# Masked multi-head attention, int8-quantised linear layer and residual addition

A Trainium2 kernel in Tile, and a series of changes to it. Each change is traced through the code, then its result is given.

The kernel runs 512 steps: eight key chunks for each of 64 halves, where a group is four heads of one batch and has two query halves, after a lead-in from step -19. In a step `scores` fills two `ps_s` tiles on PE, ScalarE writes their Exp to an "e" tile, Pool adds them into `sums`, and `product` multiplies the previous step's tile by the values into `ps_av`; `maxima` finds row maxima one half and one step ahead. The projections, transposes, denominators and linear layer are spread over the 16 slots of a group and share one PSUM slot through `bank`. Closures in `later` are flushed near the end of their step and those in `next_step` in the following one. `tc.manual_schedule` keeps PE, DVE, Activation and Pool in written order, while tracked dependencies and slot releases order the engines and DMAs against each other.

## The reference

~~~python
import numpy as np
import jax
import jax.numpy as jnp
def _softmax(x, axis=-1):
    return jax.nn.softmax(x, axis=axis)
def _gelu(x):
    return jax.nn.gelu(x, approximate=True)
def _silu(x):
    return jax.nn.silu(x)
def _sigmoid(x):
    return jax.nn.sigmoid(x)
def _layernorm(x, axis=-1, eps=1e-05):
    m = jnp.mean(x, axis=axis, keepdims=True)
    v = jnp.var(x, axis=axis, keepdims=True)
    return (x - m) / jnp.sqrt(v + eps)
def _scatter_add(tgt, idx, src, axis=0):
    return tgt.at[idx].add(src)
def _segment_sum(src, seg, n):
    return jax.ops.segment_sum(src, seg, n)
kernel_name = 'mk_adaln_ffn_d1_seqx_r2_d1fd78'
def setup_inputs(seed: int=0):
    np.random.seed(seed)
    _w = jnp.asarray
    def _rec_inputs():
        import jax
        import jax.numpy as jnp
        _rk = jax.random.key(seed)
        x = 7.22e-05 + 1 * jax.random.normal(jax.random.fold_in(_rk, 1), (8, 512, 1024), jnp.float32)
        _lenS = 512 - jax.random.randint(jax.random.fold_in(_rk, 7), (8,), 0, max(1, 512 // 4) + 1, jnp.int32)
        _lenS2 = 512 - jax.random.randint(jax.random.fold_in(_rk, 8), (8,), 0, max(1, 512 // 4) + 1, jnp.int32)
        cond_2048 = jax.random.bernoulli(jax.random.fold_in(_rk, 11), 0.8975, (8, 1024)).astype(jnp.float32)
        return (x, cond_2048)
    x, cond_2048 = _rec_inputs()
    def _L0_cond_setup():
        import jax, jax.numpy as jnp
        import numpy as np
        import math
        D_MODEL = 512
        NUM_HEAD = 16
        NEG_INF = -1e+30
        key = jax.random.key(seed)
        k_x, k_m, k_q, k_k, k_v = jax.random.split(key, 5)
        B, C, T = (4, D_MODEL, 1024)
        x = jax.random.normal(k_x, (B, C, T), dtype=jnp.float32)
        mask = (jax.random.uniform(k_m, (B, T)) < 0.9).astype(jnp.float32)
        limit = math.sqrt(6.0 / (C + C))
        Wq = jax.random.uniform(k_q, (C, C), minval=-limit, maxval=limit, dtype=jnp.float32)
        Wk = jax.random.uniform(k_k, (C, C), minval=-limit, maxval=limit, dtype=jnp.float32)
        Wv = jax.random.uniform(k_v, (C, C), minval=-limit, maxval=limit, dtype=jnp.float32)
        b = jnp.zeros((1,), dtype=jnp.float32)
        return {'x': x, 'mask': mask, 'Wq': Wq, 'Wk': Wk, 'Wv': Wv, 'b': b}
    _L0_cond_all = _L0_cond_setup()
    _L0_cond_in = {k: v for k, v in _L0_cond_all.items() if k in ('Wq', 'Wk', 'Wv', 'b')}
    del _L0_cond_all
    def _L0_ffn_setup():
        import jax, jax.numpy as jnp
        import numpy as np
        EPS = 1e-07
        def per_token_quant_int8(x, eps=EPS):
            absmax = jnp.max(jnp.abs(x), axis=-1, keepdims=True)
            scale = jnp.maximum(absmax, eps) / 127.0
            q = jnp.clip(jnp.round(x / scale), -128, 127).astype(jnp.int8)
            return (q, scale)
        key = jax.random.key(seed)
        k1, k2, k3, k4 = jax.random.split(key, 4)
        B, S, IN, OUT = (4, 2048, 1024, 1024)
        x = jax.random.normal(k1, (B, S, IN), dtype=jnp.float32)
        weight = jax.random.randint(k2, (OUT, IN), -127, 128, dtype=jnp.int32).astype(jnp.int8)
        w_scale = jax.random.uniform(k3, (OUT, 1), dtype=jnp.float32) * 0.01 + 0.0001
        bias = jax.random.normal(k4, (OUT,), dtype=jnp.float32)
        return {'x': x, 'weight': weight, 'w_scale': w_scale, 'bias': bias}
    _L0_ffn_all = _L0_ffn_setup()
    _L0_ffn_in = {k: v for k, v in _L0_ffn_all.items() if k in ('weight', 'w_scale', 'bias')}
    del _L0_ffn_all
    return {'x': x, 'cond_2048': cond_2048, 'L0_cond_Wq': _L0_cond_in['Wq'], 'L0_cond_Wk': _L0_cond_in['Wk'], 'L0_cond_Wv': _L0_cond_in['Wv'], 'L0_cond_b': _L0_cond_in['b'], 'L0_ffn_weight': _L0_ffn_in['weight'], 'L0_ffn_w_scale': _L0_ffn_in['w_scale'], 'L0_ffn_bias': _L0_ffn_in['bias']}
def reference(x, cond_2048, L0_cond_Wq, L0_cond_Wk, L0_cond_Wv, L0_cond_b, L0_ffn_weight, L0_ffn_w_scale, L0_ffn_bias):
    import jax
    import jax.numpy as jnp
    def _L0_cond_ref(x, mask, Wq, Wk, Wv, b):
        import jax, jax.numpy as jnp
        import numpy as np
        import math
        D_MODEL = 512
        NUM_HEAD = 16
        NEG_INF = -1e+30
        B, C, T = x.shape
        H = NUM_HEAD
        Dh = C // H
        def proj(W):
            y = jnp.einsum('oc,bct->bto', W, x)
            return y.reshape(B, T, H, Dh).transpose(0, 2, 1, 3)
        Q, K, V = (proj(Wq), proj(Wk), proj(Wv))
        att = jnp.einsum('bhqd,bhkd->bhqk', Q, K) * (1.0 / math.sqrt(Dh))
        att = att + b[0]
        m = mask[:, None, None, :]
        att = att * m + (1.0 - m) * NEG_INF
        att = jax.nn.softmax(att, axis=-1)
        y = jnp.einsum('bhqk,bhkd->bhqd', att, V)
        y = y.transpose(0, 2, 1, 3).reshape(B, T, C)
        return y.transpose(0, 2, 1)
    def _L0_ffn_ref(x, weight, w_scale, bias):
        import jax, jax.numpy as jnp
        import numpy as np
        EPS = 1e-07
        def per_token_quant_int8(x, eps=EPS):
            absmax = jnp.max(jnp.abs(x), axis=-1, keepdims=True)
            scale = jnp.maximum(absmax, eps) / 127.0
            q = jnp.clip(jnp.round(x / scale), -128, 127).astype(jnp.int8)
            return (q, scale)
        q, in_scale = per_token_quant_int8(x)
        acc = jnp.einsum('bsk,nk->bsn', q, weight, preferred_element_type=jnp.int32)
        out = acc.astype(jnp.float32) * in_scale * w_scale[:, 0] + bias
        return out.astype(jnp.float16)
    x = x + _L0_ffn_ref(_L0_cond_ref(x, cond_2048, L0_cond_Wq, L0_cond_Wk, L0_cond_Wv, L0_cond_b), L0_ffn_weight, L0_ffn_w_scale, L0_ffn_bias)
    return x
_drawn_inputs = setup_inputs
def setup_inputs(seed=0):
    import zlib
    import numpy as np
    out = dict(_drawn_inputs(seed))
    spreads = {}
    factors = {}
    for name, (base, spread) in spreads.items():
        noise = np.random.default_rng([zlib.crc32(name.encode()), seed]).standard_normal(out[name].shape)
        drawn = base * np.exp(spread * noise) if base else spread * noise
        out[name] = jnp.asarray(drawn.astype(out[name].dtype))
    for name, factor in factors.items():
        out[name] = (out[name] * factor).astype(out[name].dtype)
    return out
~~~

## The kernel

This version passes the check below.

~~~python
import math
from contextlib import ExitStack
import concourse.bass as bass
import concourse.tile as tile
from concourse import mybir
from concourse.masks import make_identity
from concourse._compat import with_exitstack
F32 = mybir.dt.float32
F16 = mybir.dt.float16
BF = mybir.dt.bfloat16
I8 = mybir.dt.int8
I32 = mybir.dt.int32
F32R = mybir.dt.float32r
AF = mybir.ActivationFunctionType
ALU = mybir.AluOpType
AX = mybir.AxisListType
PSUM = bass.MemoryType.PSUM
P = 128
DH = 32
HG = P // DH
HALF = 512
NEG = 1e30
HIGH = 3.0e38
ROUND = 12582912.0
EPS = 1e-7
@with_exitstack
def kernel_body(
    ctx: ExitStack,
    tc: tile.TileContext,
    x: bass.AP,
    cond: bass.AP,
    condT: bass.AP,
    wqT: bass.AP,
    wkT: bass.AP,
    wvT: bass.AP,
    att_b: bass.AP,
    w8T: bass.AP,
    w_scale: bass.AP,
    bias: bass.AP,
    out: bass.AP,
):
    nc = tc.nc
    B, C, T = x.shape
    N = out.shape[2]
    NG = C // P
    NT = T // P
    NH = T // HALF
    HN = HALF // P
    n_groups = B * NG
    n_halves = n_groups * NH
    n_steps = n_halves * NT
    SG = NH * NT
    UH = HG * HN
    SCALE = 1.0 / math.sqrt(DH)
    const = ctx.enter_context(tc.tile_pool(name="const", bufs=1))
    xpool = ctx.enter_context(tc.tile_pool(name="x", bufs=5))
    mpool = ctx.enter_context(tc.tile_pool(name="mask", bufs=2))
    qkpool = ctx.enter_context(tc.tile_pool(name="qk", bufs=2))
    stack = ctx.enter_context(tc.tile_pool(name="stack", bufs=4))
    epool = ctx.enter_context(tc.tile_pool(name="e", bufs=3))
    small = ctx.enter_context(tc.tile_pool(name="small", bufs=2))
    work = ctx.enter_context(tc.tile_pool(name="work", bufs=1))
    ps_s = ctx.enter_context(tc.tile_pool(name="ps_s", bufs=2, space=PSUM))
    ps_m = ctx.enter_context(tc.tile_pool(name="ps_m", bufs=1, space=PSUM))
    ps_av = ctx.enter_context(tc.tile_pool(name="ps_av", bufs=1, space=PSUM))
    ps_job = ctx.enter_context(tc.tile_pool(name="ps_job", bufs=1, space=PSUM))
    def bank(name, dtype=F32, shape=(P, HALF)):
        return ps_job.tile(list(shape), dtype, tag="job", name=name)
    x_sb = {}
    def load_x(b, c):
        x_sb[b, c] = xpool.tile([P, T], F32, tag="x", name=f"x_{b}_{c}")
        nc.sync.dma_start(x_sb[b, c], x[b, c * P : (c + 1) * P, :])
    w_qk = {}
    def load_w(i, which):
        cols = slice(i % NG * P, (i % NG + 1) * P)
        name, src = (("wq", wqT), ("wk", wkT))[which]
        w = const.tile([P, NG, P], F32, tag=name, name=f"{name}_{i}")
        nc.sync.dma_start(w, src[:, cols].rearrange("(c p) o -> p c o", p=P))
        w_qk[i, which] = w
    wv_sb = const.tile([P, NG, C], F32, tag="wv", name="wv")
    load_w(0, 0)
    load_x(0, 0)
    load_x(0, 1)
    nb = const.tile([P, 1], F32, tag="nb", name="nb")
    nc.sync.dma_start(nb, att_b[0].partition_broadcast(P))
    cT = const.tile([P, B, NT], F32, tag="cT", name="cT")
    nc.sync.dma_start(cT, condT)
    nc.vector.tensor_scalar(nb, nb, NEG, None, ALU.add)
    ident = const.tile([P, P], BF, tag="ident", name="ident")
    make_identity(nc, ident)
    ones_b = const.tile([P, P], BF, tag="ones_b", name="ones_b")
    nc.gpsimd.memset(ones_b, 1.0)
    ones_f = const.tile([P, DH], F32, tag="ones_f", name="ones_f")
    nc.gpsimd.memset(ones_f, 1.0)
    rounding = const.tile([P, 2], F32, tag="rounding", name="rounding")
    nc.gpsimd.memset(rounding[:, 0:1], ROUND)
    nc.gpsimd.memset(rounding[:, 1:2], -ROUND)
    parts = []
    for a in range(2):
        part = const.tile([P, HN, HG, DH], BF, tag=f"part{a}", name=f"part{a}")
        nc.gpsimd.memset(part, 0.0)
        parts.append(part)
    w8_sb = const.tile([P, NT, N], BF, tag="w8", name="w8_sb")
    ws_sb = const.tile([P, N], F32, tag="ws", name="ws_sb")
    bias_sb = const.tile([P, N], F32, tag="bias", name="bias_sb")
    def load_ffn():
        nc.sync.dma_start(ws_sb, w_scale[0].partition_broadcast(P))
        nc.sync.dma_start(bias_sb, bias[0].partition_broadcast(P))
        for k in range(NT):
            w8 = work.tile([P, N // 4], I32, tag=("o", "o16")[k % 2], name=f"w8raw_{k}")
            nc.sync.dma_start(w8, w8T[k * P : (k + 1) * P, :])
            nc.gpsimd.tensor_copy(w8_sb[:, k, :], w8.bitcast(I8))
    masks = {}
    def load_mask(b):
        raw = work.tile([P, T], F32, tag="xr", name=f"mask_{b}")
        nc.sync.dma_start(raw, cond[b].partition_broadcast(P))
        masks[b] = raw
    def prepare_mask(b):
        raw = masks[b]
        top = mpool.tile([P, 1], F32, tag="top", name=f"top_{b}")
        nc.vector.tensor_reduce(top, raw, AX.X, ALU.max)
        row = mpool.tile([P, T], BF, tag="row", name=f"row_{b}")
        nc.vector.tensor_scalar(row, raw, top, nb, ALU.subtract, ALU.mult)
        kbias = mpool.tile([P, NT], F32, tag="kbias", name=f"kbias_{b}")
        nc.vector.tensor_scalar(kbias, cT[:, b, :], top, nb, ALU.subtract, ALU.mult)
        masks[b] = row, top, kbias
    full = {}
    splits = {}
    def project(i, which, h, part):
        b, g = divmod(i, NG)
        name = "qk"[which]
        w = w_qk[i, which]
        cols = slice(h * HALF, (h + 1) * HALF)
        if part == 0:
            jobs[name] = bank(f"{name}ps_{i}_{h}")
        acc = jobs[name]
        for c in range(part * NG // 2, (part + 1) * NG // 2):
            nc.tensor.matmul(acc, w[:, c, :], x_sb[b, c][:, cols], start=(c == 0), stop=(c == NG - 1))
        if part == 0:
            return
        if h == 0:
            high = work.tile([P, T], F32R, tag=f"{name}h", name=f"{name}h_{i}")
            low = work.tile([P, T], F32R, tag=f"{name}l", name=f"{name}l_{i}")
            splits[i, which] = high, low
        high, low = splits[i, which]
        f = qkpool.tile([P, HALF], F32, tag=f"{name}{h}", name=f"{name}f_{i}_{h}")
        full[i, which, h] = f
        top = masks[b][1]
        for dst in (high[:, cols], f):
            if which == 0:
                nc.scalar.activation(dst, acc, AF.Copy, scale=top)
            else:
                nc.scalar.copy(dst, acc)
        def rest():
            if which == 0:
                nc.vector.scalar_tensor_tensor(
                    low[:, cols], acc, top, high[:, cols].bitcast(F32), ALU.mult, ALU.subtract
                )
            else:
                nc.vector.tensor_tensor(
                    low[:, cols], acc, high[:, cols].bitcast(F32), ALU.subtract
                )
        later.append(rest)
    v_sb = {}
    def project_v(i, h, part):
        b, g = divmod(i, NG)
        HK = NT // 2
        if part == 0:
            jobs["v"] = bank(f"vps_{i}_{h}", shape=(P, HK, P))
        if h == 0 and part == 0:
            v_sb[i] = work.tile([P, NT, P], F32, tag="v", name=f"v_{i}", bufs=2)
        acc = jobs["v"]
        for t in range(part * HK // 2, (part + 1) * HK // 2):
            k = h * HK + t
            for c in range(NG):
                nc.tensor.matmul(
                    acc[:, t, :],
                    x_sb[b, c][:, k * P : (k + 1) * P],
                    wv_sb[:, c, g * P : (g + 1) * P],
                    start=(c == 0),
                    stop=(c == NG - 1),
                )
        if part == 1:
            nc.scalar.copy(v_sb[i][:, h * HK : (h + 1) * HK, :], acc)
    stacks = {}
    def stack_head(i, j, which):
        order = ((0, 0, 1, 1), (0, 1, 0, 1))[which]
        high_low = splits[i, which]
        s = stack.tile([P, T], F32R, tag="qk"[which], name=f"{'qk'[which]}s_{i}_{j}")
        for a, part in enumerate(order):
            nc.sync.dma_start(
                s[a * DH : (a + 1) * DH, :].bitcast(F32),
                high_low[part][j * DH : (j + 1) * DH, :].bitcast(F32),
            )
        stacks[i, j, which] = s
    tops = {}
    def maxima(k):
        X, u = divmod(k, UH)
        i, h = divmod(X, NH)
        j, n = divmod(u, HN)
        q, kk = stacks[i, j, 0], stacks[i, j, 1]
        row = masks[i // NG][0]
        if u == 0:
            tops[X] = small.tile([P, HN, HG], F32, tag="tops", name=f"tops_{X}")
        acc = ps_m.tile([P, NH, HALF], F32, tag="m", name=f"mps_{k}")
        n0 = h * HN + n
        for a in range(NH):
            nc.tensor.matmul(
                acc[:, a, :],
                q[:, n0 * P : (n0 + 1) * P],
                kk[:, a * HALF : (a + 1) * HALF],
                start=True,
                stop=True,
            )
        rest = work.tile([P, T], BF, tag="rest", name=f"rest_{k}")
        nc.vector.tensor_tensor_reduce(
            out=rest,
            in0=acc.rearrange("p h t -> p (h t)"),
            in1=row,
            scale=-1.0,
            scalar=HIGH,
            op0=ALU.add,
            op1=ALU.min,
            accum_out=tops[X][:, n, j : j + 1],
        )
    shifts = {}
    def split_tops(X):
        left = tops.pop(X)
        part = parts[X % 2]
        for s in range(3):
            piece = part[:, :, :, s]
            nc.gpsimd.tensor_copy(piece, left)
            if s < 2:
                nc.gpsimd.tensor_tensor(left, left, piece, ALU.subtract)
    def place_tops(X):
        tr = bank(f"trps_{X}", BF, (P, HN, P))
        for n in range(HN):
            nc.tensor.transpose(tr[:, n, :], parts[X % 2][:, n].rearrange("p j r -> p (j r)"), ident)
        shifts[X] = small.tile([P, HN, P], BF, tag="shift", name=f"shift_{X}")
        nc.vector.tensor_copy(shifts[X], tr)
    exps = {}
    sums = {}
    def scores(s):
        X, kc = divmod(s, NT)
        i, h = divmod(X, NH)
        kbias = masks[i // NG][2]
        q = full[i, 0, h]
        kh, k0 = divmod(kc, HN)
        k = full[i, 1, kh]
        shift = shifts[X].rearrange("p n t -> p (n t)")
        accs = [ps_s.tile([P, 2, HALF], F32, tag="s", name=f"sps_{s}_{a}") for a in range(2)]
        for j in range(HG):
            r = slice(j * DH, (j + 1) * DH)
            nc.tensor.matmul(
                accs[j // 2][:, j % 2, :], ones_b[r, :], shift[r, :], start=True, stop=False
            )
        for j in range(HG):
            r = slice(j * DH, (j + 1) * DH)
            nc.tensor.matmul(
                accs[j // 2][:, j % 2, :],
                k[r, k0 * P : (k0 + 1) * P],
                q[r, :],
                start=False,
                stop=True,
            )
        e = epool.tile([P, HG, HALF], F32, tag="e", name=f"e_{s}")
        for a, acc in enumerate(accs):
            nc.scalar.activation(
                e[:, 2 * a : 2 * a + 2, :], acc, AF.Exp, bias=kbias[:, kc : kc + 1], scale=SCALE
            )
        exps[s] = e
    def add_up(s):
        X, kc = divmod(s, NT)
        if kc == 0:
            return
        if kc == 1:
            sums[X] = work.tile([P, HG, HALF], F32, tag="sum", name=f"sum_{X}", bufs=2)
        other = exps[s - 1] if kc == 1 else sums[X]
        pieces = HG if s % SG in (9, 15) else 1
        for a in range(pieces):
            js = slice(a * HG // pieces, (a + 1) * HG // pieces)
            nc.gpsimd.tensor_tensor(sums[X][:, js, :], other[:, js, :], exps[s][:, js, :], ALU.add)
    accs_av = {}
    ys = {}
    def product(s):
        X, kc = divmod(s, NT)
        i, h = divmod(X, NH)
        if kc == 0:
            accs_av[X] = ps_av.tile([P, HALF], F32, tag="av", name=f"av_{X}")
        for j in range(HG):
            r = slice(j * DH, (j + 1) * DH)
            nc.tensor.matmul(
                accs_av[X][r, :],
                v_sb[i][:, kc, r],
                exps[s][:, j, :],
                start=(kc == 0),
                stop=(kc == NT - 1),
            )
        if kc == NT - 1:
            if h == 0:
                ys[i] = work.tile([P, T], F32, tag="y", name=f"y_{i}", bufs=2)
            nc.scalar.copy(ys[i][:, h * HALF : (h + 1) * HALF], accs_av.pop(X))
    dens = {}
    def denominators(X):
        acc = bank(f"dps_{X}")
        for j in range(HG):
            nc.tensor.matmul(
                acc[j * DH : (j + 1) * DH, :], ones_f, sums[X][:, j, :], start=True, stop=True
            )
        del sums[X]
        dens[X] = work.tile([P, HALF], F32, tag="den", name=f"den_{X}")
        nc.vector.tensor_copy(dens[X], acc)
    def normalise(X, step):
        i, h = divmod(X, NH)
        d = dens[X]
        if step < HN:
            piece = d[:, step * P : (step + 1) * P]
            nc.vector.reciprocal(piece, piece)
        else:
            y = ys[i][:, h * HALF : (h + 1) * HALF]
            nc.vector.tensor_tensor(y, y, d, ALU.mult)
    quants = {}
    def quantise(i, step):
        y = ys[i]
        if step == 0:
            scale = small.tile([P, 1], F32, tag="scale", name=f"scale_{i}")
            nc.vector.tensor_reduce(scale, y, AX.X, ALU.max, apply_absolute_value=True)
            nc.vector.tensor_scalar(scale, scale, EPS, 1.0 / 127.0, ALU.max, ALU.mult)
            inv = small.tile([P, 1], F32, tag="inv", name=f"inv_{i}")
            nc.vector.reciprocal(inv, scale)
            quants[i] = inv, scale
        elif step == 1:
            nc.scalar.activation(y, y, AF.Identity, bias=rounding[:, 0:1], scale=quants[i][0])
        else:
            qt = work.tile([P, T], BF, tag="qt", name=f"qt_{i}")
            nc.scalar.activation(qt, y, AF.Identity, bias=rounding[:, 1:2])
            del ys[i]
            quants[i] = qt, quants[i][1]
    outs = {}
    def turn(i):
        qt, scale = quants.pop(i)
        tr = bank(f"qtps_{i}", BF, (P, NT, P))
        for k in range(NT):
            nc.tensor.transpose(tr[:, k, :], qt[:, k * P : (k + 1) * P], ident)
        qT = work.tile([P, NT, P], BF, tag="qT", name=f"qT_{i}")
        nc.vector.tensor_scalar(qT, tr, -128.0, 127.0, ALU.max, ALU.min)
        outs[i] = qT, scale
    def linear(i, h):
        b, g = divmod(i, NG)
        if h == 0:
            xr = work.tile([P, T], F32, tag="xr", name=f"xr_{i}")
            nc.sync.dma_start(xr, x[b, g * P : (g + 1) * P, :])
            o = work.tile([P, N], F32, tag="o", name=f"o_{i}")
            o16 = work.tile([P, N], F16, tag="o16", name=f"o16_{i}")
            outs[i] += xr, o, o16
        qT, scale, xr, o, o16 = outs[i]
        cols = slice(h * HALF, (h + 1) * HALF)
        acc = bank(f"fps_{i}_{h}")
        for k in range(NT):
            nc.tensor.matmul(acc, qT[:, k, :], w8_sb[:, k, cols], start=(k == 0), stop=(k == NT - 1))
        def rest():
            nc.vector.scalar_tensor_tensor(
                o[:, cols], acc, scale, ws_sb[:, cols], ALU.mult, ALU.mult
            )
        def finish():
            nc.gpsimd.tensor_tensor(o16[:, cols], o[:, cols], bias_sb[:, cols], ALU.add)
            nc.gpsimd.tensor_tensor(o[:, cols], o16[:, cols], xr[:, cols], ALU.add)
            if h == NH - 1:
                nc.sync.dma_start(out[b, g * P : (g + 1) * P, :], o)
                del outs[i]
        later.append(rest)
        next_step.append(finish)
    ctx.enter_context(
        tc.manual_schedule(
            engines={
                mybir.EngineType.PE,
                mybir.EngineType.DVE,
                mybir.EngineType.Activation,
                mybir.EngineType.Pool,
            }
        )
    )
    jobs = {}
    later = []
    next_step = []
    def flush(items):
        while items:
            items.pop(0)()
    LEAD = 1
    Q0 = 13 - 2 * SG
    def group(i):
        return 0 <= i < n_groups
    def half(X):
        return 0 <= X < n_halves
    def before_units(i, slot):
        if slot == 6 and group(i - 1):
            denominators(2 * i - 1)
        if slot == 12 and group(i):
            denominators(2 * i)
        if slot in (7, 15):
            X = 2 * i + (1 if slot == 7 else 2)
            if half(X):
                place_tops(X)
    def between_units(i, slot):
        if slot in (13, 14) and group(i + 2):
            project(i + 2, 0, 0, slot - 13)
        if slot in (0, 1) and group(i + 1):
            project(i + 1, 0, 1, slot)
        if 2 <= slot < 6 and group(i + 1):
            h, part = divmod(slot - 2, 2)
            project(i + 1, 1, h, part)
        if 8 <= slot < 12 and group(i + 1):
            h, part = divmod(slot - 8, 2)
            project_v(i + 1, h, part)
        if slot == 15 and group(i - 1):
            turn(i - 1)
        if slot in (6, 12) and group(i - 2):
            linear(i - 2, slot // 12)
    def after_units(i, slot):
        if 6 <= slot <= 10 and group(i - 1):
            normalise(2 * i - 1, slot - 6)
        if slot >= 12 and group(i):
            normalise(2 * i, slot - 12)
        if slot == 0 and group(i - 1):
            normalise(2 * i - 2, 4)
        if 11 <= slot <= 13 and group(i - 1):
            quantise(i - 1, slot - 11)
        if group(i + 1):
            b, g = divmod(i + 1, NG)
            if slot in (1, 2, 4, 6):
                stack_head(i + 1, (slot + 1) // 2 if slot > 1 else 0, 0)
            if slot in (5, 6):
                stack_head(i + 1, slot - 5, 1)
                if slot == 6:
                    stack_head(i + 1, 2, 1)
                    stack_head(i + 1, 3, 1)
            if slot in (2, 6) and group(i + 2):
                load_w(i + 2, slot // 6)
            if g == NG - 2 and slot == 13 and b + 1 < B:
                load_mask(b + 1)
            if g == NG - 1 and b + 1 < B:
                if slot == 1:
                    prepare_mask(b + 1)
                if slot == 7:
                    load_x(b + 1, 0)
                if slot == 11:
                    for c in range(1, NG):
                        load_x(b + 1, c)
    load_mask(0)
    load_x(0, 2)
    load_x(0, 3)
    load_w(0, 1)
    prepare_mask(0)
    for s in range(Q0, n_steps):
        i, slot = divmod(s, SG)
        if s >= 0:
            scores(s)
        if s >= 1:
            product(s - 1)
        late = s % NT == NT - 1
        if late and half((s + 1) // NT):
            split_tops((s + 1) // NT)
        flush(next_step)
        if late and s >= 1:
            add_up(s - 1)
        if s >= 0 and s % NT != NT - 2:
            add_up(s)
        before_units(i, slot)
        k = 2 * (s + NT + LEAD)
        if 0 <= k < n_halves * UH:
            maxima(k)
        between_units(i, slot)
        if 0 <= k < n_halves * UH:
            maxima(k + 1)
        flush(later)
        after_units(i, slot)
        if s == 8 - SG:
            load_ffn()
        if s == 3 - SG:
            nc.sync.dma_start(wv_sb, wvT.rearrange("(c p) o -> p c o", p=P))
    last = n_groups - 1
    product(n_steps - 1)
    normalise(2 * last, 4)
    denominators(2 * last + 1)
    for h in range(NH):
        linear(last - 1, h)
        flush(later)
        flush(next_step)
    for step in range(5):
        normalise(2 * last + 1, step)
    for step in range(3):
        quantise(last, step)
    turn(last)
    for h in range(NH):
        linear(last, h)
        flush(later)
        flush(next_step)
def kernel(
    x,
    cond_2048,
    L0_cond_Wq,
    L0_cond_Wk,
    L0_cond_Wv,
    L0_cond_b,
    L0_ffn_weight,
    L0_ffn_w_scale,
    L0_ffn_bias,
):
    import numpy as np
    import concourse.bacc as bacc
    from concourse.bass_utils import run_bass_kernel_spmd as run
    x = np.asarray(x)
    cond = np.asarray(cond_2048)
    B, C, T = x.shape
    n_out = np.asarray(L0_ffn_weight).shape[0]
    ins = {
        "x": x,
        "cond": cond,
        "condT": cond.reshape(B, T // P, P).transpose(2, 0, 1),
        "wqT": np.asarray(L0_cond_Wq).T,
        "wkT": np.asarray(L0_cond_Wk).T,
        "wvT": np.asarray(L0_cond_Wv).T,
        "att_b": np.asarray(L0_cond_b).reshape(1, 1),
        "w8T": np.ascontiguousarray(np.asarray(L0_ffn_weight).T).view(np.int32),
        "w_scale": np.asarray(L0_ffn_w_scale).reshape(1, n_out),
        "bias": np.asarray(L0_ffn_bias).reshape(1, n_out),
    }
    nc = bacc.Bacc("TRN2", target_bir_lowering=False, num_devices=1)
    arrays, args = {}, []
    for name, a in ins.items():
        a = np.ascontiguousarray(a)
        arrays[f"in_{name}"] = a
        args.append(
            nc.dram_tensor(
                f"in_{name}", a.shape, mybir.dt.from_np(a.dtype), kind="ExternalInput"
            ).ap()
        )
    args.append(nc.dram_tensor("out_0", (B, C, n_out), F32, kind="ExternalOutput").ap())
    with tile.TileContext(nc) as tc:
        kernel_body(tc, *args)
    r = run(nc, [arrays], core_ids=[0])
    return r.results[0]["out_0"]
~~~

## The check

Each version is built for the chip and then run in the instruction-level simulator with its race detector on. The run must end, and the outputs must be finite and agree with the reference within bounds. A version can fail by a data race (a PSUM bank conflict among them), a semaphore race, a deadlock, NaN or inf, wrong values, a read of memory that it has not written, or a refusal by the build. The simulator fills memory that was never written with NaN and refuses most reads of bytes that still belong to an earlier tile. Tile gives a tile its slot at its first write; tiles of one tag take their slots in the order in which the code first writes them, while other ready work may be reordered; a deadlock over slots is found when the kernel is built.

## Change 1, to the kernel above

This one passes the check and is taken as given; some later changes start from it.

~~~diff
--- before.py
+++ after.py
@@ -276,7 +276,7 @@
         if kc == 1:
             sums[X] = work.tile([P, HG, HALF], F32, tag="sum", name=f"sum_{X}", bufs=2)
         other = exps[s - 1] if kc == 1 else sums[X]
-        pieces = HG if s % SG in (9, 15) else 1
+        pieces = HG if s % SG in (10, 15) else 1
         for a in range(pieces):
             js = slice(a * HG // pieces, (a + 1) * HG // pieces)
             nc.gpsimd.tensor_tensor(sums[X][:, js, :], other[:, js, :], exps[s][:, js, :], ALU.add)
~~~

## Change 2, on top of change 1

~~~diff
--- before.py
+++ after.py
@@ -51,6 +51,7 @@
     n_steps = n_halves * NT
     SG = NH * NT
     UH = HG * HN
+    NOT_SUMMED = 2
     SCALE = 1.0 / math.sqrt(DH)
     const = ctx.enter_context(tc.tile_pool(name="const", bufs=1))
     xpool = ctx.enter_context(tc.tile_pool(name="x", bufs=5))
@@ -64,7 +65,10 @@
     ps_m = ctx.enter_context(tc.tile_pool(name="ps_m", bufs=1, space=PSUM))
     ps_av = ctx.enter_context(tc.tile_pool(name="ps_av", bufs=1, space=PSUM))
     ps_job = ctx.enter_context(tc.tile_pool(name="ps_job", bufs=1, space=PSUM))
+    early = ["projections"]
     def bank(name, dtype=F32, shape=(P, HALF)):
+        if early[0] == "projections":
+            return ps_s.tile(list(shape), dtype, tag="s", name=name)
         return ps_job.tile(list(shape), dtype, tag="job", name=name)
     x_sb = {}
     def load_x(b, c):
@@ -115,15 +119,23 @@
         raw = work.tile([P, T], F32, tag="xr", name=f"mask_{b}")
         nc.sync.dma_start(raw, cond[b].partition_broadcast(P))
         masks[b] = raw
-    def prepare_mask(b):
-        raw = masks[b]
-        top = mpool.tile([P, 1], F32, tag="top", name=f"top_{b}")
-        nc.vector.tensor_reduce(top, raw, AX.X, ALU.max)
-        row = mpool.tile([P, T], BF, tag="row", name=f"row_{b}")
-        nc.vector.tensor_scalar(row, raw, top, nb, ALU.subtract, ALU.mult)
-        kbias = mpool.tile([P, NT], F32, tag="kbias", name=f"kbias_{b}")
-        nc.vector.tensor_scalar(kbias, cT[:, b, :], top, nb, ALU.subtract, ALU.mult)
-        masks[b] = row, top, kbias
+    def prepare_mask(b, step):
+        if step == 0:
+            raw = masks[b]
+            top = mpool.tile([P, 1], F32, tag="top", name=f"top_{b}")
+            nc.vector.tensor_reduce(top, raw, AX.X, ALU.max)
+            less = mpool.tile([P, 1], F32, tag="less", name=f"less_{b}")
+            nc.vector.tensor_scalar(less, top, -1.0, None, ALU.mult)
+            kbias = mpool.tile([P, NT], F32, tag="kbias", name=f"kbias_{b}")
+            nc.vector.tensor_scalar(kbias, cT[:, b, :], top, nb, ALU.subtract, ALU.mult)
+            row = mpool.tile([P, T], BF, tag="row", name=f"row_{b}")
+            masks[b] = row, top, kbias, raw, less
+        elif step == 1:
+            _, _, _, raw, less = masks[b]
+            nc.scalar.activation(raw, raw, AF.Identity, bias=less)
+        else:
+            row, _, _, raw, _ = masks[b]
+            nc.scalar.activation(row, raw, AF.Copy, scale=nb)
     full = {}
     splits = {}
     def project(i, which, h, part):
@@ -202,7 +214,8 @@
         row = masks[i // NG][0]
         if u == 0:
             tops[X] = small.tile([P, HN, HG], F32, tag="tops", name=f"tops_{X}")
-        acc = ps_m.tile([P, NH, HALF], F32, tag="m", name=f"mps_{k}")
+        pool, tag = (ps_s, "s") if early[0] and k % 3 else (ps_m, "m")
+        acc = pool.tile([P, NH, HALF], F32, tag=tag, name=f"mps_{k}")
         n0 = h * HN + n
         for a in range(NH):
             nc.tensor.matmul(
@@ -271,7 +284,7 @@
         exps[s] = e
     def add_up(s):
         X, kc = divmod(s, NT)
-        if kc == 0:
+        if kc == 0 or s >= n_steps - NOT_SUMMED:
             return
         if kc == 1:
             sums[X] = work.tile([P, HG, HALF], F32, tag="sum", name=f"sum_{X}", bufs=2)
@@ -303,11 +316,18 @@
     dens = {}
     def denominators(X):
         acc = bank(f"dps_{X}")
-        for j in range(HG):
-            nc.tensor.matmul(
-                acc[j * DH : (j + 1) * DH, :], ones_f, sums[X][:, j, :], start=True, stop=True
-            )
-        del sums[X]
+        terms = [sums.pop(X)]
+        if X == n_halves - 1:
+            terms += [exps[s] for s in range(n_steps - NOT_SUMMED, n_steps)]
+        for a, term in enumerate(terms):
+            for j in range(HG):
+                nc.tensor.matmul(
+                    acc[j * DH : (j + 1) * DH, :],
+                    ones_f,
+                    term[:, j, :],
+                    start=(a == 0),
+                    stop=(a == len(terms) - 1),
+                )
         dens[X] = work.tile([P, HALF], F32, tag="den", name=f"den_{X}")
         nc.vector.tensor_copy(dens[X], acc)
     def normalise(X, step):
@@ -343,7 +363,9 @@
         for k in range(NT):
             nc.tensor.transpose(tr[:, k, :], qt[:, k * P : (k + 1) * P], ident)
         qT = work.tile([P, NT, P], BF, tag="qT", name=f"qT_{i}")
-        nc.vector.tensor_scalar(qT, tr, -128.0, 127.0, ALU.max, ALU.min)
+        later.append(
+            lambda: nc.vector.tensor_scalar(qT, tr, -128.0, 127.0, ALU.max, ALU.min)
+        )
         outs[i] = qT, scale
     def linear(i, h):
         b, g = divmod(i, NG)
@@ -439,8 +461,8 @@
             if g == NG - 2 and slot == 13 and b + 1 < B:
                 load_mask(b + 1)
             if g == NG - 1 and b + 1 < B:
-                if slot == 1:
-                    prepare_mask(b + 1)
+                if slot < 3:
+                    prepare_mask(b + 1, slot)
                 if slot == 7:
                     load_x(b + 1, 0)
                 if slot == 11:
@@ -450,14 +472,23 @@
     load_x(0, 2)
     load_x(0, 3)
     load_w(0, 1)
-    prepare_mask(0)
+    for step in range(3):
+        prepare_mask(0, step)
     for s in range(Q0, n_steps):
         i, slot = divmod(s, SG)
+        if s == -NT - LEAD:
+            early[0] = "maxima"
+        if s == 0:
+            early[0] = None
         if s >= 0:
             scores(s)
+        k = 2 * (s + NT + LEAD)
+        units = 0 <= k < n_halves * UH
+        late = s % NT == NT - 1
+        if late and units:
+            maxima(k)
         if s >= 1:
             product(s - 1)
-        late = s % NT == NT - 1
         if late and half((s + 1) // NT):
             split_tops((s + 1) // NT)
         flush(next_step)
@@ -466,11 +497,10 @@
         if s >= 0 and s % NT != NT - 2:
             add_up(s)
         before_units(i, slot)
-        k = 2 * (s + NT + LEAD)
-        if 0 <= k < n_halves * UH:
+        if units and not late:
             maxima(k)
         between_units(i, slot)
-        if 0 <= k < n_halves * UH:
+        if units:
             maxima(k + 1)
         flush(later)
         after_units(i, slot)
@@ -480,17 +510,20 @@
             nc.sync.dma_start(wv_sb, wvT.rearrange("(c p) o -> p c o", p=P))
     last = n_groups - 1
     product(n_steps - 1)
+    denominators(2 * last + 1)
     normalise(2 * last, 4)
-    denominators(2 * last + 1)
-    for h in range(NH):
-        linear(last - 1, h)
-        flush(later)
-        flush(next_step)
     for step in range(5):
         normalise(2 * last + 1, step)
-    for step in range(3):
+    linear(last - 1, 0)
+    quantise(last, 0)
+    flush(later)
+    linear(last - 1, 1)
+    for step in range(1, 3):
         quantise(last, step)
+    flush(later)
+    flush(next_step)
     turn(last)
+    flush(later)
     for h in range(NH):
         linear(last, h)
         flush(later)
~~~

The change borrows `ps_s` before step 0, splits `prepare_mask`, issues some `maxima` earlier, leaves two steps to `denominators`, defers the `qT` write and reorders the tail. Two things are to be checked: whether the last `denominators` can get the single "den" slot where it now stands relative to `normalise(2 * last, 4)`, and whether the last two `exps` enter the denominator exactly once.

The "den" tag is in `work`, which has `bufs=1`. `denominators(62)` fills it at slot 12 of group 31, `normalise` turns it into reciprocals at slots 12 to 15, and its last reader is the multiply in `normalise(2 * last, 4)`, in the tail. The tail now calls `denominators(2 * last + 1)` first. Its `nc.vector.tensor_copy(dens[X], acc)` needs the single slot, which is released after that multiply. The multiply is also on DVE, behind the copy, and `tc.manual_schedule` keeps DVE in written order. The copy waits for the multiply and the multiply for the copy. The copy's source keeps the one "job" slot, so `linear(last - 1, 0)` cannot open its accumulator either.

`add_up` returns for `s` of 510 and 511, so `sums[63]` holds `kc` 0 to 5, and `terms` adds the two missing tiles. Each head has its own 32 partitions of `acc`, and the Trainium skill's PSUM page says `first_mm` clears only the quadrants written. Each tile is counted once, but the kernel deadlocks at the copy.

Verdict: it deadlocks.

Result: the version deadlocked.

~~~text
DeadlockException: Deadlock detected!
Tile xr_31_21967 (needed by I-21968, InstDMACopy from kernel.py::374) is waiting for a slot of tag 'xr' of pool 'work' (bufs=1); all of that tag's slots are held by xr_30_21919.
Tile fps_30_0_21923 (needed by I-21924, InstMatmult from kernel.py::382) is waiting for a slot of tag 'job' of pool 'ps_job' (bufs=1); all of that tag's slots are held by dps_63_21898.
Tile den_63_21911 (needed by I-21912, InstTensorCopy from kernel.py::332) is waiting for a slot of tag 'den' of pool 'work' (bufs=1); all of that tag's slots are held by den_62_21808.
If the tiles on a line above must be live at the same time, raise bufs= for their tag or give some of them another tag.
  line 572, in kernel: with tile.TileContext(nc) as tc:
~~~

## Change 3, to the kernel above

~~~diff
--- before.py
+++ after.py
@@ -343,7 +343,9 @@
         for k in range(NT):
             nc.tensor.transpose(tr[:, k, :], qt[:, k * P : (k + 1) * P], ident)
         qT = work.tile([P, NT, P], BF, tag="qT", name=f"qT_{i}")
-        nc.vector.tensor_scalar(qT, tr, -128.0, 127.0, ALU.max, ALU.min)
+        later.append(
+            lambda: nc.vector.tensor_scalar(qT, tr, -128.0, 127.0, ALU.max, ALU.min)
+        )
         outs[i] = qT, scale
     def linear(i, h):
         b, g = divmod(i, NG)
~~~

The change makes `turn` append the clamp that writes `qT` to `later` instead of issuing it at once. Two things are to be checked: whether `tr` is read before the next `bank` tile needs the single "job" slot in the loop, and whether the write of `qT` is issued before `linear` reads it on every path, the tail included.

`turn(i - 1)` runs in `between_units` at slot 15, and `flush(later)` follows in the same step, after `maxima(k + 1)`, which draws on `ps_m`. No `bank` call lies between them. In the loop the clamp therefore reads `tr` and frees the single "job" slot before a later step asks for it, and `linear` reads that `qT` no earlier than slot 6 of the next group, or in the tail for group 30.

The tail has no flush between `turn(last)` and `linear(last, 0)`. The transposes of group 31 fill `tr`, which holds the job slot, while the clamp sits in `later`. `linear(last, 0)` issues matmuls that write a new `bank` tile and read `qT`; `flush(later)` issues the clamp after them. The first matmul waits for the job slot. The slot waits for the clamp to read `tr`. The clamp writes `qT` and, by the tracked write-after-read, waits for the matmuls. No member of the circle can move.

The same order reads `qT` unwritten, a second fault; the deadlock stops the build.

Verdict: it deadlocks.

Result: the version deadlocked.

~~~text
DeadlockException: Deadlock detected!
Tile fps_31_0_21943 (needed by I-21944, InstMatmult from kernel.py::362) is waiting for a slot of tag 'job' of pool 'ps_job' (bufs=1); all of that tag's slots are held by qtps_31_21929.
If the tiles on a line above must be live at the same time, raise bufs= for their tag or give some of them another tag.
  line 541, in kernel: with tile.TileContext(nc) as tc:
~~~

## Change 4, on top of change 1

~~~diff
--- before.py
+++ after.py
@@ -51,6 +51,7 @@
     n_steps = n_halves * NT
     SG = NH * NT
     UH = HG * HN
+    NOT_SUMMED = 2
     SCALE = 1.0 / math.sqrt(DH)
     const = ctx.enter_context(tc.tile_pool(name="const", bufs=1))
     xpool = ctx.enter_context(tc.tile_pool(name="x", bufs=5))
@@ -303,11 +304,18 @@
     dens = {}
     def denominators(X):
         acc = bank(f"dps_{X}")
-        for j in range(HG):
-            nc.tensor.matmul(
-                acc[j * DH : (j + 1) * DH, :], ones_f, sums[X][:, j, :], start=True, stop=True
-            )
-        del sums[X]
+        terms = [sums.pop(X)]
+        if X == n_halves - 1:
+            terms += [exps[s] for s in range(n_steps - NOT_SUMMED, n_steps)]
+        for a, term in enumerate(terms):
+            for j in range(HG):
+                nc.tensor.matmul(
+                    acc[j * DH : (j + 1) * DH, :],
+                    ones_f,
+                    term[:, j, :],
+                    start=(a == 0),
+                    stop=(a == len(terms) - 1),
+                )
         dens[X] = work.tile([P, HALF], F32, tag="den", name=f"den_{X}")
         nc.vector.tensor_copy(dens[X], acc)
     def normalise(X, step):
@@ -343,7 +351,9 @@
         for k in range(NT):
             nc.tensor.transpose(tr[:, k, :], qt[:, k * P : (k + 1) * P], ident)
         qT = work.tile([P, NT, P], BF, tag="qT", name=f"qT_{i}")
-        nc.vector.tensor_scalar(qT, tr, -128.0, 127.0, ALU.max, ALU.min)
+        later.append(
+            lambda: nc.vector.tensor_scalar(qT, tr, -128.0, 127.0, ALU.max, ALU.min)
+        )
         outs[i] = qT, scale
     def linear(i, h):
         b, g = divmod(i, NG)
~~~

The change makes the last `denominators` add the final two `exps` tiles by matmul beside `sums[X]`, and makes `turn` append its write of `qT` to `later`. Two things are to be checked: whether each step's `exps` enters the last denominator exactly once, given what `add_up` sums, and whether `qT` is written before `linear` reads it in the loop and the tail.

`add_up` has no test on `NOT_SUMMED`. At `s` = 511 `late` is true, so `add_up(s - 1)` adds step 510 and `add_up(s)` adds step 511, and `sums[63]` holds all eight chunks. `denominators(63)` then puts `exps[510]` and `exps[511]` into `terms` as well. Both enter the last denominator twice, so columns 512 to 1023 of group 31's `y` would be too small. That is a fault of values, visible only in a run.

In the loop `turn` at slot 15 is followed by `flush(later)` in the same step, before any other `bank` call or any `linear`. In the tail `linear(last, 0)` comes directly after `turn(last)`. The transposed tile `tr` holds the one "job" slot, and its only reader, the clamp, is still in `later`. The first matmul of `linear` needs that slot for `acc`. The clamp is issued behind the matmuls that read `qT`, so its write of `qT` must wait for them. Matmul, slot and clamp wait in a ring, and the build stops there, ahead of the wrong sums.

Verdict: it deadlocks.

Result: the version deadlocked.

~~~text
DeadlockException: Deadlock detected!
Tile fps_31_0_21951 (needed by I-21952, InstMatmult from kernel.py::370) is waiting for a slot of tag 'job' of pool 'ps_job' (bufs=1); all of that tag's slots are held by qtps_31_21937.
If the tiles on a line above must be live at the same time, raise bufs= for their tag or give some of them another tag.
  line 549, in kernel: with tile.TileContext(nc) as tc:
~~~

## Change 5, on top of change 1

~~~diff
--- before.py
+++ after.py
@@ -51,6 +51,7 @@
     n_steps = n_halves * NT
     SG = NH * NT
     UH = HG * HN
+    NOT_SUMMED = 2
     SCALE = 1.0 / math.sqrt(DH)
     const = ctx.enter_context(tc.tile_pool(name="const", bufs=1))
     xpool = ctx.enter_context(tc.tile_pool(name="x", bufs=5))
@@ -64,7 +65,10 @@
     ps_m = ctx.enter_context(tc.tile_pool(name="ps_m", bufs=1, space=PSUM))
     ps_av = ctx.enter_context(tc.tile_pool(name="ps_av", bufs=1, space=PSUM))
     ps_job = ctx.enter_context(tc.tile_pool(name="ps_job", bufs=1, space=PSUM))
+    early = ["projections"]
     def bank(name, dtype=F32, shape=(P, HALF)):
+        if early[0] == "projections":
+            return ps_s.tile(list(shape), dtype, tag="s", name=name)
         return ps_job.tile(list(shape), dtype, tag="job", name=name)
     x_sb = {}
     def load_x(b, c):
@@ -115,15 +119,23 @@
         raw = work.tile([P, T], F32, tag="xr", name=f"mask_{b}")
         nc.sync.dma_start(raw, cond[b].partition_broadcast(P))
         masks[b] = raw
-    def prepare_mask(b):
-        raw = masks[b]
-        top = mpool.tile([P, 1], F32, tag="top", name=f"top_{b}")
-        nc.vector.tensor_reduce(top, raw, AX.X, ALU.max)
-        row = mpool.tile([P, T], BF, tag="row", name=f"row_{b}")
-        nc.vector.tensor_scalar(row, raw, top, nb, ALU.subtract, ALU.mult)
-        kbias = mpool.tile([P, NT], F32, tag="kbias", name=f"kbias_{b}")
-        nc.vector.tensor_scalar(kbias, cT[:, b, :], top, nb, ALU.subtract, ALU.mult)
-        masks[b] = row, top, kbias
+    def prepare_mask(b, step):
+        if step == 0:
+            raw = masks[b]
+            top = mpool.tile([P, 1], F32, tag="top", name=f"top_{b}")
+            nc.vector.tensor_reduce(top, raw, AX.X, ALU.max)
+            less = mpool.tile([P, 1], F32, tag="less", name=f"less_{b}")
+            nc.vector.tensor_scalar(less, top, -1.0, None, ALU.mult)
+            kbias = mpool.tile([P, NT], F32, tag="kbias", name=f"kbias_{b}")
+            nc.vector.tensor_scalar(kbias, cT[:, b, :], top, nb, ALU.subtract, ALU.mult)
+            row = mpool.tile([P, T], BF, tag="row", name=f"row_{b}")
+            masks[b] = row, top, kbias, raw, less
+        elif step == 1:
+            _, _, _, raw, less = masks[b]
+            nc.scalar.activation(raw, raw, AF.Identity, bias=less)
+        else:
+            row, _, _, raw, _ = masks[b]
+            nc.scalar.activation(row, raw, AF.Copy, scale=nb)
     full = {}
     splits = {}
     def project(i, which, h, part):
@@ -202,7 +214,8 @@
         row = masks[i // NG][0]
         if u == 0:
             tops[X] = small.tile([P, HN, HG], F32, tag="tops", name=f"tops_{X}")
-        acc = ps_m.tile([P, NH, HALF], F32, tag="m", name=f"mps_{k}")
+        pool, tag = (ps_s, "s") if early[0] and k % 3 else (ps_m, "m")
+        acc = pool.tile([P, NH, HALF], F32, tag=tag, name=f"mps_{k}")
         n0 = h * HN + n
         for a in range(NH):
             nc.tensor.matmul(
@@ -271,7 +284,7 @@
         exps[s] = e
     def add_up(s):
         X, kc = divmod(s, NT)
-        if kc == 0:
+        if kc == 0 or s >= n_steps - NOT_SUMMED:
             return
         if kc == 1:
             sums[X] = work.tile([P, HG, HALF], F32, tag="sum", name=f"sum_{X}", bufs=2)
@@ -303,11 +316,18 @@
     dens = {}
     def denominators(X):
         acc = bank(f"dps_{X}")
-        for j in range(HG):
-            nc.tensor.matmul(
-                acc[j * DH : (j + 1) * DH, :], ones_f, sums[X][:, j, :], start=True, stop=True
-            )
-        del sums[X]
+        terms = [sums.pop(X)]
+        if X == n_halves - 1:
+            terms += [exps[s] for s in range(n_steps - NOT_SUMMED, n_steps)]
+        for a, term in enumerate(terms):
+            for j in range(HG):
+                nc.tensor.matmul(
+                    acc[j * DH : (j + 1) * DH, :],
+                    ones_f,
+                    term[:, j, :],
+                    start=(a == 0),
+                    stop=(a == len(terms) - 1),
+                )
         dens[X] = work.tile([P, HALF], F32, tag="den", name=f"den_{X}")
         nc.vector.tensor_copy(dens[X], acc)
     def normalise(X, step):
@@ -343,7 +363,9 @@
         for k in range(NT):
             nc.tensor.transpose(tr[:, k, :], qt[:, k * P : (k + 1) * P], ident)
         qT = work.tile([P, NT, P], BF, tag="qT", name=f"qT_{i}")
-        nc.vector.tensor_scalar(qT, tr, -128.0, 127.0, ALU.max, ALU.min)
+        later.append(
+            lambda: nc.vector.tensor_scalar(qT, tr, -128.0, 127.0, ALU.max, ALU.min)
+        )
         outs[i] = qT, scale
     def linear(i, h):
         b, g = divmod(i, NG)
@@ -439,8 +461,8 @@
             if g == NG - 2 and slot == 13 and b + 1 < B:
                 load_mask(b + 1)
             if g == NG - 1 and b + 1 < B:
-                if slot == 1:
-                    prepare_mask(b + 1)
+                if slot < 3:
+                    prepare_mask(b + 1, slot)
                 if slot == 7:
                     load_x(b + 1, 0)
                 if slot == 11:
@@ -450,14 +472,23 @@
     load_x(0, 2)
     load_x(0, 3)
     load_w(0, 1)
-    prepare_mask(0)
+    for step in range(3):
+        prepare_mask(0, step)
     for s in range(Q0, n_steps):
         i, slot = divmod(s, SG)
+        if s == -NT - LEAD:
+            early[0] = "maxima"
+        if s == 0:
+            early[0] = None
         if s >= 0:
             scores(s)
+        k = 2 * (s + NT + LEAD)
+        units = 0 <= k < n_halves * UH
+        late = s % NT == NT - 1
+        if late and units:
+            maxima(k)
         if s >= 1:
             product(s - 1)
-        late = s % NT == NT - 1
         if late and half((s + 1) // NT):
             split_tops((s + 1) // NT)
         flush(next_step)
~~~

The change borrows `ps_s` before step 0, splits `prepare_mask`, adds a `maxima(k)` call ahead of `product` in `late` steps, leaves two steps to `denominators` and defers the `qT` write. Two things are to be checked: whether the `maxima` calls of a `late` step leave `tops[X]` complete for `split_tops`, and whether `qT` is written before every `linear` that reads it, including after `turn(last)`.

A `late` step has `s` = 8m - 1, so `k` = 2 * (`s` + 9) = 16(m + 1): unit 0 of half m + 1. `split_tops` in that step takes half m, whose sixteen units ended in the step before. The old `maxima(k)` call after `before_units` remains, so unit 0 runs twice. With `u == 0` the second call replaces `tops[m + 1]` by a new tile, writes column 0 again, and the other fifteen units fill the rest. The first tile is never read; of the two "tops" slots, it and half m's are free to go by then. `tops` is complete and the repeat only costs time.

The loop flushes `later` in the step of each `turn`. The tail calls `turn(last)` and then `linear(last, 0)` with no flush between. `tr` holds the only "job" slot until the clamp reads it. The first matmul of `linear` waits for that slot for `acc`. The clamp is issued after the matmuls that read `qT`, and as a write after read it waits for them. The ring closes and the build deadlocks.

Verdict: it deadlocks.

Result: the version deadlocked.

~~~text
DeadlockException: Deadlock detected!
Tile fps_31_0_22354 (needed by I-22355, InstMatmult from kernel.py::382) is waiting for a slot of tag 'job' of pool 'ps_job' (bufs=1); all of that tag's slots are held by qtps_31_22340.
If the tiles on a line above must be live at the same time, raise bufs= for their tag or give some of them another tag.
  line 570, in kernel: with tile.TileContext(nc) as tc:
~~~

## Change 6, on top of change 1

~~~diff
--- before.py
+++ after.py
@@ -51,6 +51,7 @@
     n_steps = n_halves * NT
     SG = NH * NT
     UH = HG * HN
+    NOT_SUMMED = 2
     SCALE = 1.0 / math.sqrt(DH)
     const = ctx.enter_context(tc.tile_pool(name="const", bufs=1))
     xpool = ctx.enter_context(tc.tile_pool(name="x", bufs=5))
@@ -64,7 +65,10 @@
     ps_m = ctx.enter_context(tc.tile_pool(name="ps_m", bufs=1, space=PSUM))
     ps_av = ctx.enter_context(tc.tile_pool(name="ps_av", bufs=1, space=PSUM))
     ps_job = ctx.enter_context(tc.tile_pool(name="ps_job", bufs=1, space=PSUM))
+    early = ["projections"]
     def bank(name, dtype=F32, shape=(P, HALF)):
+        if early[0] == "projections":
+            return ps_s.tile(list(shape), dtype, tag="s", name=name)
         return ps_job.tile(list(shape), dtype, tag="job", name=name)
     x_sb = {}
     def load_x(b, c):
@@ -115,15 +119,23 @@
         raw = work.tile([P, T], F32, tag="xr", name=f"mask_{b}")
         nc.sync.dma_start(raw, cond[b].partition_broadcast(P))
         masks[b] = raw
-    def prepare_mask(b):
-        raw = masks[b]
-        top = mpool.tile([P, 1], F32, tag="top", name=f"top_{b}")
-        nc.vector.tensor_reduce(top, raw, AX.X, ALU.max)
-        row = mpool.tile([P, T], BF, tag="row", name=f"row_{b}")
-        nc.vector.tensor_scalar(row, raw, top, nb, ALU.subtract, ALU.mult)
-        kbias = mpool.tile([P, NT], F32, tag="kbias", name=f"kbias_{b}")
-        nc.vector.tensor_scalar(kbias, cT[:, b, :], top, nb, ALU.subtract, ALU.mult)
-        masks[b] = row, top, kbias
+    def prepare_mask(b, step):
+        if step == 0:
+            raw = masks[b]
+            top = mpool.tile([P, 1], F32, tag="top", name=f"top_{b}")
+            nc.vector.tensor_reduce(top, raw, AX.X, ALU.max)
+            less = mpool.tile([P, 1], F32, tag="less", name=f"less_{b}")
+            nc.vector.tensor_scalar(less, top, -1.0, None, ALU.mult)
+            kbias = mpool.tile([P, NT], F32, tag="kbias", name=f"kbias_{b}")
+            nc.vector.tensor_scalar(kbias, cT[:, b, :], top, nb, ALU.subtract, ALU.mult)
+            row = mpool.tile([P, T], BF, tag="row", name=f"row_{b}")
+            masks[b] = row, top, kbias, raw, less
+        elif step == 1:
+            _, _, _, raw, less = masks[b]
+            nc.scalar.activation(raw, raw, AF.Identity, bias=less)
+        else:
+            row, _, _, raw, _ = masks[b]
+            nc.scalar.activation(row, raw, AF.Copy, scale=nb)
     full = {}
     splits = {}
     def project(i, which, h, part):
@@ -202,7 +214,8 @@
         row = masks[i // NG][0]
         if u == 0:
             tops[X] = small.tile([P, HN, HG], F32, tag="tops", name=f"tops_{X}")
-        acc = ps_m.tile([P, NH, HALF], F32, tag="m", name=f"mps_{k}")
+        pool, tag = (ps_s, "s") if early[0] and k % 3 else (ps_m, "m")
+        acc = pool.tile([P, NH, HALF], F32, tag=tag, name=f"mps_{k}")
         n0 = h * HN + n
         for a in range(NH):
             nc.tensor.matmul(
@@ -271,7 +284,7 @@
         exps[s] = e
     def add_up(s):
         X, kc = divmod(s, NT)
-        if kc == 0:
+        if kc == 0 or s >= n_steps - NOT_SUMMED:
             return
         if kc == 1:
             sums[X] = work.tile([P, HG, HALF], F32, tag="sum", name=f"sum_{X}", bufs=2)
@@ -303,11 +316,18 @@
     dens = {}
     def denominators(X):
         acc = bank(f"dps_{X}")
-        for j in range(HG):
-            nc.tensor.matmul(
-                acc[j * DH : (j + 1) * DH, :], ones_f, sums[X][:, j, :], start=True, stop=True
-            )
-        del sums[X]
+        terms = [sums.pop(X)]
+        if X == n_halves - 1:
+            terms += [exps[s] for s in range(n_steps - NOT_SUMMED, n_steps)]
+        for a, term in enumerate(terms):
+            for j in range(HG):
+                nc.tensor.matmul(
+                    acc[j * DH : (j + 1) * DH, :],
+                    ones_f,
+                    term[:, j, :],
+                    start=(a == 0),
+                    stop=(a == len(terms) - 1),
+                )
         dens[X] = work.tile([P, HALF], F32, tag="den", name=f"den_{X}")
         nc.vector.tensor_copy(dens[X], acc)
     def normalise(X, step):
@@ -343,7 +363,9 @@
         for k in range(NT):
             nc.tensor.transpose(tr[:, k, :], qt[:, k * P : (k + 1) * P], ident)
         qT = work.tile([P, NT, P], BF, tag="qT", name=f"qT_{i}")
-        nc.vector.tensor_scalar(qT, tr, -128.0, 127.0, ALU.max, ALU.min)
+        later.append(
+            lambda: nc.vector.tensor_scalar(qT, tr, -128.0, 127.0, ALU.max, ALU.min)
+        )
         outs[i] = qT, scale
     def linear(i, h):
         b, g = divmod(i, NG)
@@ -439,8 +461,8 @@
             if g == NG - 2 and slot == 13 and b + 1 < B:
                 load_mask(b + 1)
             if g == NG - 1 and b + 1 < B:
-                if slot == 1:
-                    prepare_mask(b + 1)
+                if slot < 3:
+                    prepare_mask(b + 1, slot)
                 if slot == 7:
                     load_x(b + 1, 0)
                 if slot == 11:
@@ -450,14 +472,23 @@
     load_x(0, 2)
     load_x(0, 3)
     load_w(0, 1)
-    prepare_mask(0)
+    for step in range(3):
+        prepare_mask(0, step)
     for s in range(Q0, n_steps):
         i, slot = divmod(s, SG)
+        if s == -NT - LEAD:
+            early[0] = "maxima"
+        if s == 0:
+            early[0] = None
         if s >= 0:
             scores(s)
+        k = 2 * (s + NT + LEAD)
+        units = 0 <= k < n_halves * UH
+        late = s % NT == NT - 1
+        if late and units:
+            maxima(k)
         if s >= 1:
             product(s - 1)
-        late = s % NT == NT - 1
         if late and half((s + 1) // NT):
             split_tops((s + 1) // NT)
         flush(next_step)
@@ -466,11 +497,10 @@
         if s >= 0 and s % NT != NT - 2:
             add_up(s)
         before_units(i, slot)
-        k = 2 * (s + NT + LEAD)
-        if 0 <= k < n_halves * UH:
+        if units and not late:
             maxima(k)
         between_units(i, slot)
-        if 0 <= k < n_halves * UH:
+        if units:
             maxima(k + 1)
         flush(later)
         after_units(i, slot)
@@ -482,15 +512,18 @@
     product(n_steps - 1)
     normalise(2 * last, 4)
     denominators(2 * last + 1)
-    for h in range(NH):
-        linear(last - 1, h)
-        flush(later)
-        flush(next_step)
     for step in range(5):
         normalise(2 * last + 1, step)
-    for step in range(3):
+    linear(last - 1, 0)
+    quantise(last, 0)
+    flush(later)
+    linear(last - 1, 1)
+    for step in range(1, 3):
         quantise(last, step)
+    flush(later)
+    flush(next_step)
     turn(last)
+    flush(later)
     for h in range(NH):
         linear(last, h)
         flush(later)
~~~

The change borrows `ps_s` before step 0, splits `prepare_mask`, moves `maxima(k)` ahead of `product` in `late` steps, leaves two steps to `denominators`, defers the `qT` write and reorders the tail. Two things are to be checked: whether `ps_s` tiles borrowed early are released without blocking `scores`, and whether the tail issues each write of `dens`, `qT` and the "job" bank in an order its readers allow.

Before `s` = -9 `bank` draws on `ps_s`, and `k` = 2 * (`s` + 9) is negative, so no `maxima` runs. The jobs there are `project` at slots 13 and 14, 0 and 1, 2 and 3, 4 and 5, the last at `s` = -11. Each is read in the step of its part 1, so none is open at -9. From -9 `bank` uses `ps_job`, and `maxima` takes "s" when `k % 3` is nonzero, its reduction issued right behind its two matmuls. The last two, `k` = 16 and 17, are issued at -1, and nothing they need comes after `scores(0)`. Both slots come free.

In the tail `normalise(2 * last, 4)` reads the "den" tile before `denominators(2 * last + 1)` writes that slot. The "job" tile of the denominators is copied at once. Each `linear(last - 1, h)` has its `rest` flushed before the next `bank` call. After `turn(last)`, `flush(later)` issues the clamp, which frees `tr` and writes `qT` before `linear(last, 0)`. Every holder's reader precedes the next writer. `add_up` leaves out steps 510 and 511, and `terms` adds each of them once.

Verdict: it passes the check.

Result: the version passed the check.

## Change 7, on top of change 6

~~~diff
--- before.py
+++ after.py
@@ -65,9 +65,9 @@
     ps_m = ctx.enter_context(tc.tile_pool(name="ps_m", bufs=1, space=PSUM))
     ps_av = ctx.enter_context(tc.tile_pool(name="ps_av", bufs=1, space=PSUM))
     ps_job = ctx.enter_context(tc.tile_pool(name="ps_job", bufs=1, space=PSUM))
-    early = ["projections"]
+    early = [True]
     def bank(name, dtype=F32, shape=(P, HALF)):
-        if early[0] == "projections":
+        if early[0]:
             return ps_s.tile(list(shape), dtype, tag="s", name=name)
         return ps_job.tile(list(shape), dtype, tag="job", name=name)
     x_sb = {}
@@ -476,10 +476,8 @@
         prepare_mask(0, step)
     for s in range(Q0, n_steps):
         i, slot = divmod(s, SG)
-        if s == -NT - LEAD:
-            early[0] = "maxima"
         if s == 0:
-            early[0] = None
+            early[0] = False
         if s >= 0:
             scores(s)
         k = 2 * (s + NT + LEAD)
~~~

The change turns `early` into a boolean that stays true until step 0, so `bank` keeps using `ps_s` while the first `maxima` also draw on it. Two things are to be checked: whether `maxima` can always get an "s" slot while a `project_v` or `project` accumulator is open across two steps, and whether every early `bank` tile is released without waiting on `scores(0)`.

From `s` = -9 to -1 `bank` and the `maxima` with nonzero `k % 3` share two "s" slots. The accumulators open across steps are `project_v` at -8 and -7, `project_v` at -6 and -5, and `project(1, 0, 0, part)` at -3 and -2, one at a time. Between parts 0 and 1 the "s" users are `k` = 4, then 7 and 8, then 13 and 14. Each tile's matmuls read stacks made earlier, and its reduction, issued on DVE directly behind them, reads the tile and `row`, never the open accumulator. One slot is always left to them in turn, so part 1 on PE is reached.

`project_v` tiles are read by `nc.scalar.copy` in the step of part 1. The `project` tile is read by two activations and by `rest`, flushed at -2. `place_tops(0)` at -1 copies its `tr` at once. Step 0 sets `early[0] = False` above `scores(0)`, so `project` at slot 0 uses `ps_job`. Every borrowed tile has its readers issued before `scores(0)`, which then gets both slots.

Verdict: it passes the check.

Result: the version passed the check.

## Change 8, on top of change 6

~~~diff
--- before.py
+++ after.py
@@ -289,7 +289,7 @@
         if kc == 1:
             sums[X] = work.tile([P, HG, HALF], F32, tag="sum", name=f"sum_{X}", bufs=2)
         other = exps[s - 1] if kc == 1 else sums[X]
-        pieces = HG if s % SG in (10, 15) else 1
+        pieces = HG if s % SG in (9, 15) else 1
         for a in range(pieces):
             js = slice(a * HG // pieces, (a + 1) * HG // pieces)
             nc.gpsimd.tensor_tensor(sums[X][:, js, :], other[:, js, :], exps[s][:, js, :], ALU.add)
~~~

The change makes `add_up` split its addition into `HG` pieces at slot 9 of a group instead of slot 10, so the first write of the second half's `sums[X]` is in four parts. Two things are to be checked: whether the four slices fill all of `sums[X]` before anything reads it, and whether the `exps` tiles are released in time for the three "e" slots.

At slot 9 `kc` is 1, `other` is `exps[s - 1]` and `pieces` is 4, so `js` runs over 0:1, 1:2, 2:3 and 3:4. The first piece takes a "sum" slot: of the two, the tile of half `X - 2` was last read by `denominators` at slot 6. The next reader is `add_up` at slot 10, one Pool instruction over 0:4, which by the tracked dependencies waits for all four pieces. The Trainium skill's GPSIMD page says successive Pool instructions do not order the eight cores against each other; the pieces cut the free axis, so each core rereads only its own partitions. `sums[X]` is whole before it is read.

`scores(s)` reuses the "e" slot of `exps[s - 3]`. The tile of slot 8 is read by `product` and by the four pieces in step 9, and its slot is wanted in step 11. The tile of slot 9 is read by the pieces in step 9 and by `product` in step 10, and its slot is wanted in step 12. Every reader is issued before the reuse, so three slots suffice.

Verdict: it passes the check.

Result: the version passed the check.
